# A change to a kernel

A Trainium2 kernel in raw Bass. Each change is traced through the code before it is run; then its result is given, and at the end why.

## The inputs

The reference program's inputs, by name, type and shape:

~~~text
L0_attn_x: float32 [8, 256, 256]
L0_attn_Wq: float32 [256, 2048]
L0_attn_bq: float32 [2048]
L0_attn_Wk: float32 [256, 2048]
L0_attn_bk: float32 [2048]
L0_attn_Wv: float32 [256, 2048]
L0_attn_bv: float32 [2048]
L0_attn_Wo: float32 [2048, 256]
L0_attn_bo: float32 [256]
L0_ffn_router: float32 [256, 8]
L0_ffn_w_up_gate: float32 [8, 256, 352]
L0_ffn_w_down: float32 [8, 176, 256]
L0_ffn_shared_w_up_gate: float32 [256, 1408]
L0_ffn_shared_w_down: float32 [704, 256]
~~~

## The kernel

This version passes the check below. Parts that the changes do not touch are left out, as marked.

~~~python
from contextlib import ExitStack
import concourse.bass as bass
from concourse import mybir
P = 128
F32 = mybir.dt.float32
F32R = mybir.dt.float32r
BF16 = mybir.dt.bfloat16
U32 = mybir.dt.uint32
ALU = mybir.AluOpType
ACT = mybir.ActivationFunctionType
AX_X = mybir.AxisListType.X
LN_EPS = 1e-5
MASKED = -3.0e38
CHUNK = 512
# ... lines 15 to 22 left out
def matmul3(nc, out, stationary, moving, first, last, **kw):
    (s_hi, s_lo), (m_hi, m_lo) = stationary, moving
    nc.tensor.matmul(out, s_hi, m_hi, start=first, stop=False, **kw)
    nc.tensor.matmul(out, s_hi, m_lo, start=False, stop=False, **kw)
    return nc.tensor.matmul(out, s_lo, m_hi, start=False, stop=last, **kw)
def pair(split, *at):
    return split.hi[at], split.lo[at]
# ... lines 30 to 34 left out
def wait_past(eng, sem, count):
    if not (isinstance(count, int) and count <= 0):
# ... lines 37 to 40 left out
class Consts:
    def __init__(self, ctx, nc, n_experts):
        sb = lambda name, shape, dt: ctx.enter_context(nc.sbuf_tensor(name, shape, dt))
        self.ident = sb("ident", [P, P], F32)
        self.ident_bf = sb("ident_bf", [P, P], BF16)
        self.before = sb("before", [P, P], BF16)
        self.ones = sb("ones", [P, P], BF16)
        self.causal = sb("causal", [P, P], BF16)
# ... lines 49 to 52 left out
    def build(self, pool, sem):
        E = self.expert_id.shape[1]
        pool.memset(self.ident[:], 0.0)
        pool.memset(self.ident_bf[:], 0.0)
        pool.memset(self.before[:], 1.0)
        pool.memset(self.ones[:], 1.0)
        pool.memset(self.causal[:], 0.0)
# ... lines 60 to 65 left out
        for m in (self.ident, self.ident_bf):
# ... lines 67 to 70 left out
        pool.affine_select(out=self.causal[:], in_=self.causal[:], compare_op=ALU.is_ge, fill=MASKED,
# ... lines 72 to 86 left out
class LayerNorm:
    def __init__(self, ctx, sems, nc, tag, D, n_xn, xn_ctx=None):
        sb = lambda name, shape: ctx.enter_context(nc.sbuf_tensor(tag + name, shape, F32))
# ... lines 90 to 102 left out
    def moments(self, dve, X, c):
        u = c % 2
        for a in range(CT):
            ins = dve.bn_stats(self.stats[u][:, a, :], X[:, c * CT + a, :])
        ins.then_inc(self.s_step, 1)
        dve.wait_ge(self.s_step, 3 * c + 1)
        for a in range(CT):
            ins = dve.bn_aggr(self.mean_var[u][:, a, :], self.stats[u][:, a, :])
        ins.then_inc(self.s_step, 1)
        dve.wait_ge(self.s_step, 3 * c + 2)
        dve.tensor_scalar(self.var_eps[u][:], self.mean_var[u][:, :, 1], LN_EPS, None,
                          ALU.add).then_inc(self.s_step, 1)
    def normalise(self, dve, X, c):
        u = c % 2
        if c >= len(self.xn):
            dve.wait_ge(self.s_tp, 2 * (c - len(self.xn) + 1))
        dve.wait_ge(self.s_rstd, c + 1)
        for a in range(CT):
            ins = dve.tensor_scalar(self.xn[c % len(self.xn)][:, a, :], X[:, c * CT + a, :],
                                    self.mean_var[u][:, a, 0:1], self.rstd[u][:, a:a + 1],
                                    ALU.subtract, ALU.mult)
        ins.then_inc(self.s_xn, 1)
    def inverse_root(self, pool, consts, c):
        pool.wait_ge(self.s_step, 3 * c + 3)
        pool.tensor_tensor(self.rstd[c % 2][:], self.var_eps[c % 2][:], consts.minus_half[:],
                           ALU.pow).then_inc(self.s_rstd, 1)
    def transpose(self, nc, pe, consts, ps, c, bank):
        pe.wait_ge(self.s_xn, c + 1)
        for k in range(self.KD):
            for a in range(CT):
                at = (bank + k) * CHUNK + a * P
                xn = self.xn[c % len(self.xn)]
                ins = nc.tensor.transpose(ps[:, at:at + P], xn[:, a, k * P:(k + 1) * P], consts.ident[:])
            ins.then_inc(self.s_tp, 1)
    def split_hi(self, nc, act, XT, ps, c, bank):
        for k in range(self.KD):
            act.wait_ge(self.s_tp, 2 * c + k + 1)
            b = (bank + k) * CHUNK
            nc.scalar.activation(XT.hi[:, k, c * CHUNK:(c + 1) * CHUNK], ps[:, b:b + CHUNK], ACT.Copy).then_inc(self.s_hi, 1)
    def split_lo(self, nc, dve, XT, ps, c, bank):
        for k in range(self.KD):
            dve.wait_ge(self.s_hi, 2 * c + k + 1)
            b = (bank + k) * CHUNK
            cols = slice(c * CHUNK, (c + 1) * CHUNK)
            sub_rounded(nc.vector, XT.lo[:, k, cols], ps[:, b:b + CHUNK], XT.hi[:, k, cols]).then_inc(self.s_lo, 1)
def ffn_block(sems, nc, tag, ps, C, X, w, x_in, out, xbuf, ybuf, fill_xbuf):
    D, E = w["router"].shape
    I = w["w_down"].shape[1]
    J = w["shared_w_down"].shape[0]
    NT = X.shape[1]
    T = NT * P
# ... lines 154 to 168 left out
    with ExitStack() as ctx:
        sb = lambda name, shape, dt=F32: ctx.enter_context(nc.sbuf_tensor(tag + name, shape, dt))
        sem = lambda name: sems.new(tag + name)
        ln = LayerNorm(ctx, sems, nc, tag, D, NCH)
# ... lines 173 to 240 left out
        bank = lambda b, n=CHUNK, p=P: ps[0:p, b * CHUNK:b * CHUNK + n]
# ... lines 242 to 248 left out
        TPB, LTB, LGB, POB = (6, 4, 6, 6), (6, 4, 6, 6), (7, 5, 7, 7), (6, 7, 6, 6)
        upc = 2 * P * 2
        assert NCH == 4 and 2 * NJ >= 12 and SUG == 3
        def pe_up(pe, n, q):
# ... lines 253 to 255 left out
            for col, m, b in tiles:
                for k in range(KD):
                    ins = matmul3(nc, bank(b, p=m), pair(SU, slice(None), k, slice(col, col + m)),
# ... lines 259 to 261 left out
        def pe_down(pe, n, q):
# ... lines 263 to 266 left out
            for a in range(CT):
                cols = slice(q % HS * CHUNK + a * P, q % HS * CHUNK + (a + 1) * P)
                ins = matmul3(nc, ps[:, 4 * CHUNK + a * D:4 * CHUNK + (a + 1) * D], pair(H, slice(0, m), cols),
                              pair(SD, slice(0, m), q), q == 0 and a % 2 == 0, q == NJ - 1 and a % 2 == 1,
                              skip_group_check=True)
            ins.then_inc(s_dn, 1)
        def act_silu(act, n, q):
# ... lines 274 to 276 left out
            nc.scalar.activation(SG[0:m, q % 2, :], bank(2 * (q % 2), p=m), ACT.Silu).then_inc(s_sg, 1)
# ... lines 278 to 295 left out
        def dve_y(dve, n):
            dve.wait_ge(s_dn, NJ * (n + 1))
            x = X[:, bass.ds(n * CT, CT), :].rearrange("p c d -> p (c d)")
# ... lines 299 to 307 left out
        def _(sp):
            def load_x(c):
                if x_in is not None:
                    sp.dma_start(X[:, c * CT:(c + 1) * CT, :],
# ... lines 312 to 327 left out
            if fill_xbuf:
# ... lines 329 to 331 left out
                for z in range(2):
                    sp.dma_start(xbuf[z * half * P:(z + 1) * half * P, :].rearrange("(p r) d -> p r d", p=P),
                                 C.zeros[:, None, :].broadcast_to([P, half, D])).then_inc(s_fill, 16)
            def load_up(e):
                src = w["w_up_gate"][bass.ds(e, 1), :, :].rearrange("a (k p) n -> p (a k) n", p=P)
                for dst, at, n in ((0, 0, P), (P, I, P), (2 * P, P, IR), (2 * P + 64, I + P, IR)):
                    sp.dma_start(raw_wu[:, :, dst:dst + n], src[:, :, at:at + n]).then_inc(s_ewu, 16)
# ... lines 339 to 359 left out
            if out is not None:
                dst = out.rearrange("(c p) d -> p c d", p=P)
                for t0, t1 in ((0, NT // 2), (NT // 2, NT - CT), (NT - CT, NT)):
# ... lines 363 to 365 left out
                    sp.dma_start(dst[:, t0:t1, :], X[:, t0:t1, :]).then_inc(s_out, 16)
                sp.wait_ge(s_out, 48)
        @block.gpsimd
        def _(pool):
            open_at_one(pool, s_oe_free)
            if fill_xbuf:
                C.build(pool, s_const)
# ... lines 373 to 375 left out
            ln.inverse_root(nc.gpsimd, C, 0)
            ln.inverse_root(nc.gpsimd, C, 1)
# ... lines 378 to 385 left out
            ln.inverse_root(nc.gpsimd, C, 2)
# ... lines 387 to 389 left out
            for c in range(NCH):
# ... lines 391 to 398 left out
                if c == 0:
                    ln.inverse_root(nc.gpsimd, C, 3)
# ... lines 401 to 403 left out
            def expert(e):
                pool.wait_ge(s_ewd_hi, e + 1)
                sub_rounded(nc.gpsimd, WD.lo[:], raw_wd[:], WD.hi[:]).then_inc(s_ewd_lo, 1)
                if not isinstance(e, int):
# ... lines 408 to 422 left out
        def _(act):
# ... lines 424 to 429 left out
            def logits(c):
                act.wait_ge(s_ltp, c + 1)
                nc.scalar.activation(LT[:, c % 2, :], bank(LTB[c], p=64), ACT.Copy).then_inc(s_lt, 1)
# ... lines 433 to 456 left out
            nc.scalar.activation(SILU0[:], C.zeros[:, 0:1], ACT.Silu)
# ... lines 458 to 465 left out
            def rows(e):
                for g, (s0, ns) in enumerate(TG):
                    act.wait_ge(s_etp, 3 * e + g + 1)
                    src = bank(4 + g, ns * D).rearrange("p (s k t) -> p k s t", k=KD, t=P)
                    dst = XET.hi[:, :, s0 * P:(s0 + ns) * P].rearrange("p k (s t) -> p k s t", t=P)
                    split_hi(dst, src).then_inc(s_ext_hi, 1)
            def silu(e, z):
# ... lines 473 to 475 left out
                nc.scalar.activation(SG[0:m, z % 2, 0:HALF], bank((0, 2, 3, 1)[z], HALF, m), ACT.Silu).then_inc(s_esg, 1)
# ... lines 477 to 491 left out
            def outs(e):
                act.wait_ge(s_oe_free, 1 + e)
                for s in range(ST):
                    act.wait_ge(s_edn, 1 + ST * e + s + 1)
                    nc.scalar.activation(OE[:, s, :], bank(EOB[s], D), ACT.Copy).then_inc(s_eo, 1)
# ... lines 497 to 515 left out
        def _(dve):
            open_at_one(dve, s_eprod, s_ehlo, s_ext_lo, s_slot)
            def moments(c):
                if x_in is not None:
                    dve.wait_ge(s_x[c], 16)
                ln.moments(nc.vector, X, c)
            def rank(c, u):
                dve.wait_ge(s_lgp, c + 1)
                lg = bank(LGB[c], CT * E).rearrange("p (a e) -> p a e", e=E)
# ... lines 525 to 539 left out
                nc.vector.tensor_tensor(OH[u][:], C.expert_id[:, None, :].broadcast_to([P, TOP_K * CT, E]),
                                        ixf[:, :, None].broadcast_to([P, TOP_K * CT, E]), ALU.is_equal).then_inc(s_rank, 1)
# ... lines 542 to 548 left out
            def slots(c, u):
                dve.wait_ge(s_pos, c + 1)
                pos = bank(POB[c], CT * E).rearrange("p (a e) -> p a e", e=E)
                nc.vector.tensor_tensor(POS[:].rearrange("p (k a) e -> p k a e", a=CT),
                                        OH[u][:].rearrange("p (k a) e -> p k a e", a=CT),
                                        pos[:, None, :, :].broadcast_to([P, TOP_K, CT, E]), ALU.mult).then_inc(s_slot, 1)
# ... lines 555 to 564 left out
            moments(0)
            moments(1)
            ln.normalise(nc.vector, X, 0)
            ln.normalise(nc.vector, X, 1)
# ... lines 569 to 582 left out
            def slot(k, n, q):
# ... lines 584 to 597 left out
                if k == 0:
                    moments(2)
# ... lines 600 to 602 left out
                elif k == 2:
                    ln.normalise(nc.vector, X, 2)
                elif k == 3:
                    ln.split_lo(nc, dve, XT, ps, 2, TPB[2])
                    moments(3)
                elif k == 5:
                    ln.normalise(nc.vector, X, 3)
# ... lines 610 to 626 left out
            def rows(e):
                for g, (s0, ns) in enumerate(TG):
                    dve.wait_ge(s_ext_hi, 3 * e + g + 1)
                    for k in range(KD):
                        src = bank(4 + g, ns * D).rearrange("p (s k t) -> p k s t", k=KD, t=P)[:, k]
# ... lines 632 to 661 left out
            def combine(tiles):
                for k in range(TOP_K):
                    for t in tiles:
# ... lines 665 to 670 left out
                        x = X[:, t, :]
# ... lines 672 to 688 left out
        def _(pe):
            open_at_one(pe, s_edn, s_eup)
            def logitsT(c):
                pe.wait_ge(ln.s_lo, 2 * c + 2)
                for k in range(KD):
                    for z, m in enumerate((XT.hi, XT.lo)):
                        ins = nc.tensor.matmul(bank(LTB[c], p=64), RT[:, k, :], m[:, k, c * CHUNK:(c + 1) * CHUNK],
                                               start=(k == 0 and z == 0), stop=(k == KD - 1 and z == 1))
                ins.then_inc(s_ltp, 1)
            def logits(c):
                pe.wait_ge(s_lt, c + 1)
                for a in range(CT):
                    at = LGB[c] * CHUNK + a * E
                    ins = nc.tensor.matmul(ps[:, at:at + E], LT[:, c % 2, a * P:(a + 1) * P], C.fold[:], start=True, stop=True)
                ins.then_inc(s_lgp, 1)
            def positions(c):
# ... lines 705 to 709 left out
                for a in range(CT):
                    at = POB[c] * CHUNK + a * E
                    o = ps[:, at:at + E]
                    nc.tensor.matmul(o, C.before[:], M[u][:, a, :], start=True, stop=False)
                    for b in range(a):
                        nc.tensor.matmul(o, C.ones[:], M[u][:, b, :], start=False, stop=False)
                    ins = nc.tensor.matmul(o, C.ones[:], CARRY[c][:], start=False, stop=True)
# ... lines 717 to 719 left out
            ln.transpose(nc, pe, C, ps, 0, TPB[0])
            ln.transpose(nc, pe, C, ps, 1, TPB[1])
# ... lines 722 to 726 left out
            def slot(k, n, q):
# ... lines 728 to 732 left out
                if k == 3:
                    pe.wait_ge(s_slot, 1 + 6)
                    ln.transpose(nc, pe, C, ps, 2, TPB[2])
# ... lines 736 to 751 left out
                elif k == 6:
                    pe.wait_ge(s_slot, 1 + 11)
                    pe.wait_ge(s_rank, 6 * 2 + 1)
                    ln.transpose(nc, pe, C, ps, 3, TPB[3])
# ... lines 756 to 762 left out
            def transposes(e):
                pe.wait_ge(s_xe, 16 * (e + 1))
                pe.wait_ge(s_ext_lo, 1 + 3 * e)
                for g, (s0, ns) in enumerate(TG):
                    for s in range(ns):
                        for k in range(KD):
                            at = (4 + g) * CHUNK + s * D + k * P
                            ins = nc.tensor.transpose(ps[:, at:at + P], XE[:, s0 + s, k * P:(k + 1) * P], C.ident[:])
                    ins.then_inc(s_etp, 1)
            def up(e):
                pe.wait_ge(s_ewu_lo, e + 1)
                pe.wait_ge(s_ext_lo, 1 + 3 * e + 3)
                for z, (col, m, b) in enumerate([(0, P, 0), (P, P, 1), (2 * P, 64 + IR, 2),
                                                 (0, P, 3), (P, P, 0), (2 * P, 64 + IR, 1)]):
                    h = z // 3
                    pe.wait_ge(s_eprod, 1 + 4 * e + (1 if z >= 4 else 0))
                    if z < 3:
                        pe.wait_ge(s_eo, 3 + ST * e - 2 + z)
                    for k in range(KD):
                        ins = matmul3(nc, bank(b, HALF, m), pair(WU, slice(None), k, slice(col, col + m)),
                                      pair(XET, slice(None), k, slice(h * HALF, (h + 1) * HALF)), k == 0, k == KD - 1)
                    ins.then_inc(s_eup, 1)
            def down(e):
                pe.wait_ge(s_ewd_lo, e + 1)
                for s in range(ST):
                    if s == 0:
                        pe.wait_ge(s_ehlo, 1 + 4 * e + 2)
                    elif (s + 1) * P > HALF >= s * P:
                        pe.wait_ge(s_ehlo, 1 + 4 * e + 4)
                    o = bank(EOB[s], D)
                    for i, m in enumerate((P, IR)):
                        ins = matmul3(nc, o, (EH[0][i][0:m, s * P:(s + 1) * P], EH[1][i][0:m, s * P:(s + 1) * P]),
                                      pair(WD, slice(0, m), i), i == 0, i == 1)
                    ins.then_inc(s_edn, 1)
            pe.wait_ge(s_prod, 2 * NJ)
            pe.wait_ge(s_y, 2)
            pe.wait_ge(s_slot, 1 + 5 * NCH)
            transposes(0)
            with pe.Fori(0, E - 1) as e:
                up(e)
                transposes(e + 1)
                down(e)
            up(E - 1)
            down(E - 1)
            pe.wait_ge(s_eo, 3 + ST * E)
            pe.wait_ge(s_eprod, 1 + 4 * E)
            def late_slot(k, n, q):
                pe_up(pe, n, q)
                if k >= 2:
                    pe_down(pe, 2 + (k - 2) // NJ, (k - 2) % NJ)
            at_slot(late_slot, 2)
            for q in range(NJ - 2, NJ):
                pe_down(pe, NCH - 1, q)
def attention_block(sems, nc, tag, ps, C, X, io):
    T, D = X.shape[1] * P, X.shape[2]
    HD = io["L0_attn_Wq"].shape[1]
    NB, S = io["L0_attn_x"].shape[0:2]
    NH = HD // D_HEAD
    KD = D // P
    HG = 4
    NG = NH // HG
    NPAIR = NB // 2
    NW = 2
    SL = HG * NW
    RG = NPAIR // NW
    NR = NG * RG
    GW = HG * D_HEAD
    NCH = T // CHUNK
    SCALE = 1.0 / float(D_HEAD) ** 0.5
    assert 2 * S == CHUNK == GW and S == 2 * P and KD == 2 and NCH == NPAIR and D == 2 * P
    with ExitStack() as ctx:
        sb = lambda name, shape, dt=F32: ctx.enter_context(nc.sbuf_tensor(tag + name, shape, dt))
        sem = lambda name: sems.new(tag + name)
        setup = ExitStack()
        ln = LayerNorm(ctx, sems, nc, tag, D, 2, setup)
        RQ = setup.enter_context(nc.sbuf_tensor(tag + "raw_q", [P, 2, KD, CHUNK], F32))
        setup.close()
        V = Split(ctx, nc, tag + "v", [P, CT, GW])
        XT = Split(ctx, nc, tag + "xT", [P, KD, T])
        XV = Split(ctx, nc, tag + "xT_pair", [P, KD, CHUNK])
        RK = sb("raw_k", [P, HG, KD, D_HEAD])
        RV = sb("raw_v", [P, KD, GW])
        RO = sb("raw_o", [P, HG, D])
        WQ = Split(ctx, nc, tag + "wq", [P, KD, HD])
        WK = Split(ctx, nc, tag + "wk", [P, HG, KD, D_HEAD])
        WV = Split(ctx, nc, tag + "wv", [P, KD, GW])
        WO = Split(ctx, nc, tag + "wo", [P, HG, D])
        BIAS = sb("bias", [P, 3, NH])
# ... lines 851 to 857 stand in the diff
        O = Split(ctx, nc, tag + "headT", [P, CHUNK])
        MX = sb("max", [P, 2, 3])
        NM = sb("neg_max", [P, 2, 2])
        SUM = sb("sum", [P, 2, 2])
        RS = sb("rsum", [P, 2, 2, 2])
        s_bo_in = sem("bo_in")
        s_bias, s_bt, s_bcol = sem("bias_in"), sem("biasT_psum"), sem("bias_cols")
        s_rk = [sem(f"raw_k_in{j}") for j in range(HG)]
        s_wq_in = [sem(f"wq_in{u}") for u in range(2)]
        s_wq_hi, s_wq_lo, s_wq_lo_late = sem("wq_hi"), sem("wq_lo"), sem("wq_lo_late")
        s_rv, s_ro = sem("raw_v_in"), sem("raw_o_in")
        s_wk, s_wv, s_wo = sem("wk"), sem("wv"), sem("wo")
        s_bo = sem("bo_added")
        s_xv = sem("xv_in")
        s_sc = sem("scores")
        s_mx, s_nm = sem("max"), sem("neg_max")
        s_exp = sem("exp")
        s_rs = sem("rsum")
        s_norm = (sem("norm0"), sem("norm1"))
        s_pt = sem("weightsT_psum")
        s_pt_hi, s_pt_lo = sem("weightsT_hi"), sem("weightsT_lo")
        s_pr, s_pr_hi, s_pr_lo = sem("proj_psum"), sem("proj_hi"), sem("proj_lo")
        s_qf = sem("q_full")
        s_eh = sem("out_steps")
        s_ya = sem("y_added")
        bank = lambda b, n=CHUNK: ps[:, b * CHUNK:b * CHUNK + n]
        SB, TB, YB, PB = (0, 1), (2, 3), 4, 6
        LNB = (4, 0, 2, 4)
        QB = HD // D_HEAD
        QT = S // QB
        NQ = QB * 2 * NW * HG * QT // CHUNK
        QC = QB // NQ
        NPR = 2 * SL + NW * CT + NQ
        QR = HD // CHUNK
        assert NPR % 2 == 0 and NW == 2 and NQ == 2 * QR
        def key_tile(d, s, first=False):
            return NQ + NPR * d + 2 * s + CT * ((s > 0) + (s > HG)) + (first and s == 0)
        def query_tile(d):
            return 1 if isinstance(d, int) and d == 0 else key_tile(d - 1, SL - 1) + 1
        def head_tile(d, s, last=False):
            if s < SL - 1:
                return key_tile(d, s) + 1
            return key_tile(d, s) + (0 if last else 1 + NQ)
        def value_tile(d, w):
            return key_tile(d, w * HG) + 2
        bank_of = lambda m: PB + m % 2
        def head_of(d, s):
            if s < 0:
                return ((d - 1) // RG) * HG + HG - 1
            if s == SL:
# ... lines 908 to 914 stand in the diff
        def _(sp):
            def load_k(g, j):
                sp.dma_start(RK[:, j, :, :], io["L0_attn_Wk"][:, bass.ds(g * GW + j * D_HEAD, D_HEAD)]
                             .rearrange("(k p) n -> p k n", p=P)).then_inc(s_rk[j], 16)
            def load_v(g):
                sp.dma_start(RV[:], io["L0_attn_Wv"][:, bass.ds(g * GW, GW)]
                             .rearrange("(k p) n -> p k n", p=P)).then_inc(s_rv, 16)
            def load_o(g):
                sp.dma_start(RO[:], io["L0_attn_Wo"][bass.ds(g * GW, GW), :]
                             .rearrange("(h p) n -> p h n", p=P)).then_inc(s_ro, 16)
            def load_pair(p):
                cols = bass.ds(p * CHUNK, CHUNK)
                for to, at in ((XV.hi, XT.hi), (XV.lo, XT.lo)):
                    sp.dma_start(to[:].bitcast(F32), at[:, :, cols].bitcast(F32)).then_inc(s_xv, 16)
            def load_q(r):
                sp.dma_start(RQ[:, r % 2, :, :], io["L0_attn_Wq"][:, q_quarter(r)]
                             .rearrange("(k p) n -> p k n", p=P)).then_inc(s_wq_in[r % 2], 16)
            load_q(0)
            load_k(0, 0)
            for z, name in enumerate(("L0_attn_bq", "L0_attn_bk", "L0_attn_bv")):
                sp.dma_start(BROW[z * NH:(z + 1) * NH, :], io[name].rearrange("(h p) -> h p", p=P)).then_inc(s_bias, 16)
            load_q(1)
            for j in range(1, HG):
                load_k(0, j)
            load_v(0)
            sp.dma_start(BO[:], io["L0_attn_bo"][None, :].broadcast_to([P, D])).then_inc(s_bo_in, 16)
            load_o(0)
            for r in range(2, QR):
                sp.wait_ge(s_wq_lo, r - 1)
                load_q(r)
            sp.wait_ge(ln.s_lo, 2)
            sp.wait_ge(ln.s_hi, 2)
            load_pair(0)
            def next_pairs(g, n):
                for p in range(n):
                    sp.wait_ge(s_pr, value_tile(RG * g + p // NW, p % NW) + CT)
                    sp.wait_ge(ln.s_lo, 2 * NCH)
                    load_pair((p + 1) % NPAIR)
            with sp.Fori(0, NG - 1) as g:
                sp.wait_ge(s_wk, 2 * HG * (g + 1))
                for j in range(HG):
                    load_k(g + 1, j)
                sp.wait_ge(s_wv, 2 * (g + 1))
                load_v(g + 1)
                next_pairs(g, NPAIR)
                sp.wait_ge(s_wo, 2 * HG * (g + 1))
                load_o(g + 1)
            next_pairs(NG - 1, NPAIR - 1)
            sp.wait_ge(s_xv, 32 * NW * NR)
        @block.gpsimd
        def _(pool):
            def split(dst_hi, dst_lo, raw, sem, count):
                nc.gpsimd.tensor_copy(dst_hi, raw).then_inc(sem, 1)
                pool.wait_ge(sem, count + 1)
                sub_rounded(nc.gpsimd, dst_lo, raw, dst_hi).then_inc(sem, 1)
            def split_k(g, j):
                hold(pool, s_rk[j], 16 * (g + 1))
                split(WK.hi[:, j], WK.lo[:, j], RK[:, j], s_wk, 2 * (HG * g + j))
            def split_v(g):
                hold(pool, s_rv, 16 * (g + 1))
                split(WV.hi[:], WV.lo[:], RV[:], s_wv, 2 * g)
            def split_o(g, j):
                hold(pool, s_ro, 16 * (g + 1))
                split(WO.hi[:, j], WO.lo[:, j], RO[:, j], s_wo, 2 * (HG * g + j))
            def norms(n, u):
                hold(pool, s_rs, 2 * n + 1)
                for t, cols in enumerate((slice(0, P), slice(P, 3 * P))):
                    nc.gpsimd.tensor_scalar(PR[:, u, 0, cols], PR[:, u, 0, cols], RS[:, u, 0, t:t + 1], None,
                                            ALU.mult).then_inc(s_norm[0], 1)
            ln.inverse_root(nc.gpsimd, C, 0)
            ln.inverse_root(nc.gpsimd, C, 1)
            split_k(0, 0)
            ln.inverse_root(nc.gpsimd, C, 2)
            ln.inverse_root(nc.gpsimd, C, 3)
            for r in range(QR // 2, QR):
                pool.wait_ge(s_wq_hi, r + 1)
                sub_rounded(nc.gpsimd, WQ.lo[:, :, q_quarter(r)], RQ[:, r % 2, :, :], WQ.hi[:, :, q_quarter(r)]
                            ).then_inc(s_wq_lo_late, 1)
            split_k(0, 1)
            split_v(0)
            split_k(0, 2)
            split_k(0, 3)
            def add_bo(c):
                pool.wait_ge(s_bo_in, 16)
                pool.wait_ge(ln.s_xn, c + 1)
                x = X[:, c * CT:(c + 1) * CT, :]
                nc.gpsimd.tensor_tensor(x, x, BO[:, None, :].broadcast_to([P, CT, D]), ALU.add).then_inc(s_bo, 1)
            def group(g, first, last):
                n0 = HG * NPAIR * g
                for j in range(HG):
                    norms(n0 + j, j % 2)
                    if first and j == 0:
                        split_o(0, 0)
                    if j:
                        pool.wait_ge(s_eh, HG + n0 + j - HG + 1)
                        split_o(g, j)
                    if first:
                        add_bo(j)
                with pool.Fori(1, NPAIR - 1) as p:
                    for j in range(HG):
                        norms(n0 + HG * p + j, j % 2)
                for j in range(HG):
                    n = n0 + HG * (NPAIR - 1) + j
                    norms(n, j % 2)
                    if not last:
                        split_k(g + 1, j)
                        if j == 2:
                            split_v(g + 1)
                        if j == HG - 1:
                            pool.wait_ge(s_eh, HG + n - 2)
                            split_o(g + 1, 0)
            group(0, True, False)
            with pool.Fori(1, NG - 1) as g:
                group(g, False, False)
            group(NG - 1, False, True)
        @block.scalar
        def _(act):
            def split_q(r):
# ... lines 1033 to 1041 stand in the diff
                    act.wait_ge(s_pt, 2 * n + b + 1)
                    nc.scalar.activation(PT.hi[:, b, :], bank(TB[b], 3 * P), ACT.Copy).then_inc(s_pt_hi, 1)
            def exps(n, u, b):
                if b == 0:
                    if not (isinstance(n, int) and n < 2):
                        act.wait_ge(s_pt, 2 * n - 2)
                    hold(act, s_nm, n + 1)
                for t, cols in enumerate((slice(0, P), slice(P, 3 * P))):
                    src = bank(SB[b], 3 * P)[:, cols]
                    nc.scalar.activation(PR[:, u, b, cols], src, ACT.Exp, bias=NM[:, b, t:t + 1], scale=SCALE,
                                         accum_out=SUM[:, b, t:t + 1]).then_inc(s_exp, 1)
            def norms(n, u):
                hold(act, s_rs, 2 * n + 2)
                for t, cols in enumerate((slice(0, P), slice(P, 3 * P))):
                    nc.scalar.activation(PR[:, u, 1, cols], PR[:, u, 1, cols], ACT.Copy, scale=RS[:, u, 1, t:t + 1]
                                         ).then_inc(s_norm[1], 1)
            def keys(m, b, h):
                hold(act, s_pr, m + 1)
                nc.scalar.activation(K.hi[:], bank(b), ACT.Identity, bias=BIAS[:, 1, bass.ds(h, 1)]).then_inc(s_pr_hi, 1)
            def queries(d):
                for r in range(NQ):
                    act.wait_ge(s_qf, NQ * d + r + 1)
                    nc.scalar.activation(q_cols(Q.hi, r), q_full(r), ACT.Copy).then_inc(s_pr_hi, 1)
                    if isinstance(d, int) and d == 0 and r < QR // 2:
                        split_q(QR // 2 + r)
            def head(m, b, h):
                hold(act, s_pr, m + 1)
                nc.scalar.activation(O.hi[:], bank(b), ACT.Identity, bias=BIAS[:, 2, bass.ds(h, 1)]).then_inc(s_pr_hi, 1)
            def values(d, w, tiles):
                for a in tiles:
                    act.wait_ge(s_pr, value_tile(d, w) + a + 1)
                    nc.scalar.activation(V.hi[:, a, :], bank(bank_of(value_tile(0, w) + a)), ACT.Copy).then_inc(s_pr_hi, 1)
            def round(d, first, last):
                for s in range(SL):
                    n = SL * d + s
                    if s % HG == 1:
                        values(d, s // HG, (2,))
                    if not (first and s == 0):
                        weightsT(n - 1)
                    exps(n, s % 2, 0)
                    if s % HG == 1:
                        values(d, s // HG, (3,))
                    if not (last and s == SL - 1):
                        keys(key_tile(d, s, first), bank_of(key_tile(0, s, first)), head_of(d, s + 1))
                    exps(n, s % 2, 1)
                    if s % HG:
                        norms(n, s % 2)
                    if s == SL - 1 and not last:
                        queries(d + 1)
                    if not (first and s == 0):
                        head(head_tile(d, s, last), bank_of(head_tile(0, s, last)), head_of(d, s - 1))
                    if s % HG == 0:
                        norms(n, s % 2)
                        values(d, s // HG, (0, 1))
            keys(0, bank_of(0), 0)
            queries(0)
            ln.split_hi(nc, act, XT, ps, 2, LNB[2])
            ln.split_hi(nc, act, XT, ps, 3, LNB[3])
            round(0, True, False)
            with act.Fori(1, NR - 1) as d:
                round(d, False, False)
            round(NR - 1, False, True)
            weightsT(SL * NR - 1)
            m = head_tile(NR - 1, SL - 1, True) + 1
            head(m, bank_of(m), NH - 1)
        @block.vector
        def _(dve):
            def split_q(r):
                dve.wait_ge(s_wq_hi, r + 1)
                sub_rounded(nc.vector, WQ.lo[:, :, q_quarter(r)], RQ[:, r % 2, :, :], WQ.hi[:, :, q_quarter(r)]
                            ).then_inc(s_wq_lo, 1)
            ln.moments(nc.vector, X, 0)
            ln.moments(nc.vector, X, 1)
# ... lines 1115 to 1128 stand in the diff
                    sub_rounded(nc.vector, PT.lo[:, b, :], bank(TB[b], 3 * P), PT.hi[:, b, :]).then_inc(s_pt_lo, 1)
            def maxes(n):
                dve.wait_ge(s_sc, n + 1)
                nc.vector.tensor_reduce(MX[:], ps[:, 0:2 * CHUNK].rearrange("p (b n) -> p b n", b=2)[:, :, 0:3 * P]
                                        .rearrange("p b (t s) -> p b t s", s=P), AX_X, ALU.max).then_inc(s_mx, 1)
                dve.wait_ge(s_mx, 2 * n + 1)
                nc.vector.tensor_tensor(MX[:, :, 1], MX[:, :, 1], MX[:, :, 2], ALU.max).then_inc(s_mx, 1)
                dve.wait_ge(s_mx, 2 * n + 2)
                nc.vector.tensor_scalar(NM[:], MX[:, :, 0:2], -SCALE, None, ALU.mult).then_inc(s_nm, 1)
            def sums(n, u, b):
                dve.wait_ge(s_exp, 4 * n + 2 * b + 2)
                nc.vector.reciprocal(RS[:, u, b, :], SUM[:, b, :]).then_inc(s_rs, 1)
            def biased_lo(m, lo, b, bias, hi):
                dve.wait_ge(s_pr_hi, m + 1)
                nc.vector.scalar_tensor_tensor(out=lo, in0=bank(b), scalar=bias, in1=hi.bitcast(F32),
                                               op0=ALU.add, op1=ALU.subtract).then_inc(s_pr_lo, 1)
# ... lines 1145 to 1165 stand in the diff
                for a in tiles:
                    dve.wait_ge(s_pr_hi, value_tile(d, w) + a + 1)
                    sub_rounded(nc.vector, V.lo[:, a, :], bank(bank_of(value_tile(0, w) + a)), V.hi[:, a, :]
                                ).then_inc(s_pr_lo, 1)
            def add_y(it):
                if isinstance(it, int) and it == 0:
                    dve.wait_ge(s_bo, NCH)
                dve.wait_ge(s_eh, HG + HG * (it + 1))
                x = X[:, bass.ds((it % NPAIR) * CT, CT), :].rearrange("p c d -> p (c d)")
                nc.vector.tensor_tensor(x, x, ps[:, YB * CHUNK:(YB + 2) * CHUNK], ALU.add).then_inc(s_ya, 1)
            def keys(m, b, h):
                biased_lo(m, K.lo[:], b, BIAS[:, 1, bass.ds(h, 1)], K.hi[:])
            def round(d, first, last):
                for s in range(SL):
                    n = SL * d + s
                    maxes(n)
                    if s % HG == 1:
                        values(d, s // HG, (2,))
                    if not (first and s == 0):
                        weightsT(n - 1)
                    sums(n, s % 2, 0)
                    if s % HG == 1:
                        values(d, s // HG, (3,))
                    if not (last and s == SL - 1):
                        keys(key_tile(d, s, first), bank_of(key_tile(0, s, first)), head_of(d, s + 1))
                    sums(n, s % 2, 1)
                    if s == SL - 1 and not last:
                        queries(d + 1)
                    if s % HG == 1 and not (first and s == 1):
                        add_y(NW * d + s // HG - 1)
                    if not (first and s == 0):
                        head(head_tile(d, s, last), bank_of(head_tile(0, s, last)), head_of(d, s - 1))
                    if s % HG == 0:
                        values(d, s // HG, (0, 1))
            keys(0, bank_of(0), 0)
            queries(0)
            ln.split_lo(nc, dve, XT, ps, 2, LNB[2])
            ln.split_lo(nc, dve, XT, ps, 3, LNB[3])
            round(0, True, False)
            with dve.Fori(1, NR - 1) as d:
                round(d, False, False)
            round(NR - 1, False, True)
            weightsT(SL * NR - 1)
            m = head_tile(NR - 1, SL - 1, True) + 1
            head(m, bank_of(m), NH - 1)
            add_y(NW * NR - 1)
        @block.tensor
        def _(pe):
            open_at_one(pe, *[s_eh] * HG)
            pe.wait_ge(s_bias, 48)
            nc.tensor.transpose(bank(TB[0], 3 * NH), BROW[:], C.ident[0:3 * NH, 0:3 * NH]).then_inc(s_bt, 1)
            ln.transpose(nc, pe, C, ps, 0, LNB[0])
            ln.transpose(nc, pe, C, ps, 1, LNB[1])
            def scores(n, w, j, count):
                pe.wait_ge(s_pr_lo, count)
                if not (isinstance(n, int) and n == 0):
                    pe.wait_ge(s_exp, 4 * n)
                for b in range(2):
                    q = lambda t: pair(Q, slice(None), w, b, slice(j * S + t * P, j * S + (t + 1) * P))
# ... lines 1225 to 1233 stand in the diff
                    pe.wait_ge(s_pr_lo, m - 1)
                for k in range(KD):
                    ins = matmul3(nc, bank(b), pair(WK, slice(None), j, k),
                                  pair(XT, slice(None), k, bass.ds(p * CHUNK, CHUNK)), k == 0, k == KD - 1)
                ins.then_inc(s_pr, 1)
            def queries(d):
                group, pairs = d // RG, d % RG
                xt = [a[:].rearrange("p k (q b g i) -> p k q b g i", q=RG, b=2 * NW, g=NG) for a in (XT.hi, XT.lo)]
                for r in range(NQ):
                    m = query_tile(d) + r
                    if isinstance(d, int) and d == 0 and r % 2 == 0:
                        if r < QR:
                            pe.wait_ge(s_wq_lo, r // 2 + 1)
                        else:
                            pe.wait_ge(s_wq_lo_late, r // 2 + 1 - QR // 2)
                    if r >= 2:
                        pe.wait_ge(s_qf, NQ * d + r - 1)
                    elif not (isinstance(d, int) and d == 0 and r == 0):
                        pe.wait_ge(s_pr_lo, m - 1)
                    width = CHUNK // QC
                    for c in range(QC):
                        o = bank(bank_of(query_tile(0) + r))[:, c * width:(c + 1) * width]
                        col = (r * QC + c) * P
                        for k in range(KD):
                            moving = tuple(a[:, k, bass.ds(pairs, 1), :, bass.ds(group, 1), :] for a in xt)
                            ins = matmul3(nc, o, pair(WQ, slice(None), k, slice(col, col + P)), moving,
                                          k == 0, k == KD - 1)
                    ins.then_inc(s_pr, 1)
            pe.wait_ge(s_bcol, 1)
            def head(n, j, m, b):
                pe.wait_ge(s_pt_lo, 2 * n + 2)
                pe.wait_ge(s_pr_lo, m - 1)
                for z in range(2):
                    v = lambda t: pair(V, slice(None), 2 * z + t, slice(j * D_HEAD, (j + 1) * D_HEAD))
                    o = bank(b)[:, z * S:(z + 1) * S]
                    matmul3(nc, o, v(0), pair(PT, slice(None), z, slice(0, S)), True, False)
                    ins = matmul3(nc, o[:, P:S], v(1), pair(PT, slice(None), z, slice(S, 3 * P)), False, True)
                ins.then_inc(s_pr, 1)
            def values(d, w, tiles):
                pe.wait_ge(s_xv, 32 * (NW * d + w + 1))
                for a in tiles:
                    m = value_tile(d, w) + a
                    pe.wait_ge(s_pr_lo, m - 1)
                    for k in range(KD):
                        ins = matmul3(nc, bank(bank_of(value_tile(0, w) + a)), pair(XV, slice(None), k, slice(a * P, (a + 1) * P)),
                                      pair(WV, slice(None), k), k == 0, k == KD - 1)
                    ins.then_inc(s_pr, 1)
            def transposes(n, u):
                if not (isinstance(n, int) and n == 0):
                    pe.wait_ge(s_pt_lo, 2 * n)
                for b in range(2):
                    pe.wait_ge(s_norm[b], 2 * n + 2)
                    for i in range(3):
                        at = TB[b] * CHUNK + i * P
                        ins = nc.tensor.transpose(ps[:, at:at + P], PR[:, u, b, i * P:(i + 1) * P], C.ident[:])
                    ins.then_inc(s_pt, 1)
            def outputs(n, j, m):
                pe.wait_ge(s_pr_lo, m + 1)
                for a in range(CT):
                    o = ps[:, YB * CHUNK + a * D:YB * CHUNK + (a + 1) * D]
                    ins = matmul3(nc, o, pair(O, slice(None), slice(a * P, (a + 1) * P)), pair(WO, slice(None), j),
                                  j == 0 and a % 2 == 0, j == HG - 1 and a % 2 == 1, skip_group_check=True)
                ins.then_inc(s_eh, 1)
            def round(d, first, last):
                g = d // RG
                for s in range(SL):
                    n, j, w = SL * d + s, s % HG, s // HG
                    scores(n, w, j, key_tile(d, s - 1, first) + 1 if s else query_tile(d) + NQ)
                    if j == 1:
                        values(d, w, (2,))
                    if first and s == 1:
                        pe.wait_ge(ln.s_lo, 2 * NCH)
                    if not (first and s == 0):
                        transposes(n - 1, (s - 1) % 2)
                    if j == 1:
                        values(d, w, (3,))
                    if not (last and s == SL - 1):
                        at = (key_tile(d, s, first), bank_of(key_tile(0, s, first)))
                        if s < SL - 1:
                            pe.wait_ge(s_wk, 2 * (head_of(d, s + 1) + 1))
                            keys(*at, (j + 1) % HG, (d % RG) * NW + (s + 1) // HG)
                        else:
                            pe.wait_ge(s_wk, 2 * (head_of(d, SL) + 1))
                            keys(*at, 0, ((d + 1) % RG) * NW)
                            queries(d + 1)
                    if not (first and s < 2):
                        if j == 2 and not (first and s == 2):
                            pe.wait_ge(s_ya, NW * d + w)
                        pe.wait_ge(s_wo, 2 * ((g if s >= 2 else (d - 1) // RG) * HG + (s - 2) % HG + 1))
                        outputs(n - 2, (s - 2) % HG, head_tile(d, s - 1) if s else head_tile(d - 1, SL - 1))
                    if j == 1:
                        pe.wait_ge(s_pr_lo, value_tile(d, w) + CT)
# ... lines 1326 to 1334 left out
            ln.transpose(nc, pe, C, ps, 2, LNB[2])
            ln.transpose(nc, pe, C, ps, 3, LNB[3])
# ... lines 1337 to 1346 left out
def macaron(nc, io, out):
    x = io["L0_attn_x"].rearrange("b t d -> (b t) d")
    T, D = x.shape
    w = {k: io["L0_ffn_" + k] for k in ("router", "w_up_gate", "w_down", "shared_w_up_gate", "shared_w_down")}
    E = w["router"].shape[1]
# ... lines 1352 to 1355 left out
    with ExitStack() as ctx:
        ps = ctx.enter_context(nc.psum_tensor("ps", [P, 8 * CHUNK], F32))
        X = ctx.enter_context(nc.sbuf_tensor("x", [P, T // P, D], F32))
        C = Consts(ctx, nc, E)
        first_sems = Sems(nc)
        ffn_block(first_sems, nc, "f1_", ps, C, X, w, x, None, xbuf, ybuf, True)
        first_sems.clear()
        attention_block(Sems(nc), nc, "at_", ps, C, X, io)
        ffn_block(Sems(nc), nc, "f2_", ps, C, X, w, None, o, xbuf, ybuf, False)
# ... lines 1365 to 1382 left out
~~~

## The check

Each version is built for the chip and then run in the instruction-level simulator with its race detector on. The run must end, and the outputs must be finite and agree with the reference within bounds. A version can fail by a data race, a semaphore race, a deadlock, NaN or inf, wrong values, a read of memory that it has not written, or a refusal by the build. The simulator fills memory that was never written with NaN and refuses most reads of bytes that still belong to an earlier tile. The race detector takes semaphore waits and drains, with what follows from them, as order. Queue order serves between TensorE's matmuls and transposes, except in the row-tile case below; on another engine it does not order a compute instruction's write after an earlier compute instruction's read, whatever the distance. It also counts as data races, when nothing orders them, two engines on one PSUM bank and 32-partition quadrant, reads included; two matmuls from different row tiles of one tiling mode into one bank and quadrant; and two Pool instructions in which different Q7 cores both read or both write the same 16 partitions, the cores being counted from each operand's start partition. A wait on an engine's compute instruction covers its earlier compute instructions. Most reads of SBUF or PSUM bytes last written under another tensor's name are refused, padding included.

## Change 1, to the kernel above

~~~diff
--- before.py
+++ after.py
@@ -851,7 +851,8 @@
         BROW = sb("bias_rows", [3 * NH, P])
         BO = sb("bo", [P, D])
         Q = Split(ctx, nc, tag + "q", [P, NW, 2, HG * S])
-        QF = sb("q_full", [P, 2, CHUNK])
+        QS = 3
+        QF = sb("q_full", [P, QS, CHUNK])
         K = Split(ctx, nc, tag + "k", [P, CHUNK])
         PR = sb("weights", [P, 2, 2, 3 * P])
         PT = Split(ctx, nc, tag + "weightsT", [P, 2, 3 * P])
@@ -908,7 +909,7 @@
                 return ((d + 1) // RG) * HG
             return (d // RG) * HG + s % HG
         q_quarter = lambda r: slice(r * CHUNK, (r + 1) * CHUNK)
-        q_full = lambda r: QF[:, r % 2, :].rearrange("p (c b i) -> p c b i", c=QC, b=2 * NW)
+        q_full = lambda r: QF[:, r % QS, :].rearrange("p (c b i) -> p c b i", c=QC, b=2 * NW)
         q_cols = lambda q, r: q[:].rearrange("p w b (i c) -> p c (w b) i", c=QB)[:, r * QC:(r + 1) * QC]
         block = ctx.enter_context(nc.Block())
         @block.sync
@@ -1033,9 +1034,9 @@
                 act.wait_ge(s_wq_in[r % 2], 16 * (r // 2 + 1))
                 nc.scalar.activation(WQ.hi[:, :, q_quarter(r)], RQ[:, r % 2, :, :], ACT.Copy).then_inc(s_wq_hi, 1)
             split_q(0)
-            split_q(1)
             ln.split_hi(nc, act, XT, ps, 0, LNB[0])
             ln.split_hi(nc, act, XT, ps, 1, LNB[1])
+            split_q(1)
             act.wait_ge(s_bcol, 1)
             def weightsT(n):
                 for b in range(2):
@@ -1115,14 +1116,12 @@
             ln.normalise(nc.vector, X, 0)
             ln.normalise(nc.vector, X, 1)
             split_q(0)
-            split_q(1)
             dve.wait_ge(s_bt, 1)
             nc.vector.tensor_copy(BIAS[:].rearrange("p z h -> p (z h)"), bank(TB[0], 3 * NH)).then_inc(s_bcol, 1)
             dve.wait_ge(s_bcol, 1)
             ln.split_lo(nc, dve, XT, ps, 0, LNB[0])
             ln.split_lo(nc, dve, XT, ps, 1, LNB[1])
-            ln.moments(nc.vector, X, 2)
-            ln.moments(nc.vector, X, 3)
+            split_q(1)
             def weightsT(n):
                 for b in range(2):
                     dve.wait_ge(s_pt_hi, 2 * n + b + 1)
@@ -1145,21 +1144,24 @@
             def query_bias(d, r):
                 m = query_tile(d) + r
                 dve.wait_ge(s_pr, m + 1)
-                if not (isinstance(d, int) and d == 0 and r == 0):
-                    dve.wait_ge(s_pr_lo, m - 1)
-                nc.vector.tensor_tensor(QF[:, r % 2, :].rearrange("p (c t) -> p c t", c=QC),
+                if r >= QS:
+                    dve.wait_ge(s_pr_lo, m - QS + 1)
+                nc.vector.tensor_tensor(QF[:, r % QS, :].rearrange("p (c t) -> p c t", c=QC),
                                         bank(bank_of(query_tile(0) + r)).rearrange("p (c t) -> p c t", c=QC),
                                         BIAS[:, 0, r * QC:(r + 1) * QC, None].broadcast_to([P, QC, CHUNK // QC]),
                                         ALU.add).then_inc(s_qf, 1)
             def queries(d):
                 query_bias(d, 0)
+                query_bias(d, 1)
                 for r in range(NQ):
-                    if r < NQ - 1:
-                        query_bias(d, r + 1)
+                    if r < NQ - 2:
+                        query_bias(d, r + 2)
                     dve.wait_ge(s_pr_hi, query_tile(d) + r + 1)
                     sub_rounded(nc.vector, q_cols(Q.lo, r), q_full(r), q_cols(Q.hi, r)).then_inc(s_pr_lo, 1)
-                    if isinstance(d, int) and d == 0 and r in (2, 4):
-                        ln.normalise(nc.vector, X, 1 + r // 2)
+                    if isinstance(d, int) and d == 0 and r in (0, 3):
+                        ln.moments(nc.vector, X, 2 + r // 3)
+                    if isinstance(d, int) and d == 0 and r in (2, 5):
+                        ln.normalise(nc.vector, X, 2 + r // 3)
             def head(m, b, h):
                 biased_lo(m, O.lo[:], b, BIAS[:, 2, bass.ds(h, 1)], O.hi[:])
             def values(d, w, tiles):
@@ -1225,9 +1227,10 @@
                     k = lambda t: pair(K, slice(None), slice(b * S, b * S + (t + 1) * P))
                     for t in range(2):
                         at = SB[b] * CHUNK + t * P
-                        o, width = ps[:, at:at + (t + 1) * P], (t + 1) * P
-                        matmul3(nc, o, q(t), k(t), True, False)
-                        ins = nc.tensor.matmul(o[:, width - P:width], C.ident_bf[:], C.causal[:], start=False, stop=True)
+                        matmul3(nc, ps[:, at:at + (t + 1) * P], q(t), k(t), True, False)
+                    o = bank(SB[b], 4 * P).rearrange("p (t s) -> p t s", s=2 * P)[:, :, 0:P]
+                    ins = nc.tensor.matmul(o, C.ident_bf[:], C.causal[:, None, :].broadcast_to([P, 2, P]),
+                                           start=False, stop=True, skip_group_check=True)
                 ins.then_inc(s_sc, 1)
             def keys(m, b, j, p):
                 if not (isinstance(m, int) and m == 0):
~~~

### Trace

1. Hunks in order.
   - `QF` grows from 2 to `QS = 3` slots of 512 fp32 (2 KiB more per partition).
   - `q_full` indexes `r % QS`.
   - ACT: `split_q(1)` moves after `ln.split_hi` of chunks 0 and 1.
   - DVE: `split_q(1)` moves after `ln.split_lo` of chunks 0 and 1; `ln.moments` of chunks 2 and 3 leave that place.
   - DVE `query_bias`: the wait `s_pr_lo >= m - 1` becomes `m - QS + 1`, only for `r >= QS`.
   - DVE `queries`: the bias runs two tiles ahead; at d = 0, `moments(2)` is at r = 0, `moments(3)` at r = 3, `normalise(2)` at r = 2, `normalise(3)` at r = 5.
   - PE `scores`: two causal matmuls per bank become one with a [P, 2, P] output, after both `matmul3` groups in that bank (banks 0 and 1).

2. Constants. S = 256, HG = 4, NW = 2, and QB*QT = S, so NQ = 256*2*2*4 / 512 = 8. The assert `NQ == 2 * QR` gives QR = 4, so HD = 2048 and QC = 2. `query_tile(0)` is 1.

3. `QF` slots. Is a slot overwritten while tile r-3 is still being read? For r = 3 at d = 0, m = 4 and the wait is `s_pr_lo >= 2`, meaning tile 1 (query 0) has its lo done. That lo itself waited on `s_pr_hi`, so ACT's read is done too. For r = 7, m = 8 and the wait is 6, which is tile 5 (r = 4). Both cover slot r % 3.

4. For r < 3 at d >= 1 no direct wait remains. `dve.wait_ge(s_pr, m + 1)` remains, and PE issues tile r = 0 only after `pe.wait_ge(s_pr_lo, m - 1)`, which lies beyond all of the previous round's query tiles. The order follows through PE, so no race there.

5. PSUM banks 6 and 7. Does a two-ahead bias starve PE? PE tile r >= 2 waits `s_qf >= NQ * d + r - 1`, which is bias r-2. DVE at iteration r has issued bias r and r+1 before waiting for tile r+2, so that condition is met.

6. Moved `split_q(1)`. `load_q(1)` fills `RQ` slot 1. The DVE part waits `s_wq_hi >= 2`, and ACT performs it after its two `split_hi`, which DVE's `split_lo` waits for anyway. SP's `load_q(3)` waits `s_wq_lo >= 2`. This runs to completion before `queries(0)` on either engine, with no cycle.

7. Moved moments. `moments(2)` reuses `mean_var[0]` and `var_eps[0]`. `normalise(0)` read them, and DVE has since passed `split_lo`, whose `s_hi` wait follows `s_tp`, which follows `s_xn`. So the overwrite is ordered. `s_step` counts also fit: 6 before, 9 after chunk 2, 12 after chunk 3.

8. Who waits for those moments? Pool's program is `inverse_root` 0, 1, `split_k(0, 0)`, `inverse_root` 2, `inverse_root` 3, and only then
   `for r in range(QR // 2, QR): pool.wait_ge(s_wq_hi, r + 1)` ... `.then_inc(s_wq_lo_late, 1)`.
   `inverse_root(3)` has `pool.wait_ge(self.s_step, 3 * c + 3)`, that is 12. So the first `s_wq_lo_late` increment needs `moments(3)` on DVE.

9. Run DVE `queries(0)` by hand.
   - Before the loop: bias 0 (waits `s_pr >= 2`) and bias 1 (3).
   - r = 0: bias 2 (`s_pr >= 4`), lo 0, `moments(2)`.
   - r = 1: bias 3 (`s_pr >= 5`), lo 1.
   - r = 2: bias 4, with m = 5, so `dve.wait_ge(s_pr, 6)`; then lo 2 and `normalise(2)`.
   - r = 3: bias 5, lo 3, then `moments(3)`.
   `moments(3)` therefore stands behind the waits of bias 4 and bias 5.

10. Run PE `queries(0)`. r = 0 waits `s_wq_lo >= 1`; r = 2 waits `s_wq_lo >= 2`. At r = 4, `r < QR` is false, so `pe.wait_ge(s_wq_lo_late, r // 2 + 1 - QR // 2)` gives `s_wq_lo_late >= 1`. Only after it does tile 5 raise `s_pr` to 6.

11. Can anything else raise those counts? The printed increments of `s_wq_lo_late` are Pool's alone. `s_step` is raised only in `moments`. `s_pr` reaches 6 only by PE's sixth tile. The cycle is closed: DVE (bias 4) waits on PE tile 5, PE waits on Pool's `s_wq_lo_late`, Pool waits on `s_step >= 12`, and `moments(3)` is on DVE behind bias 4. In the old order both moments came before `queries(0)`, so Pool never depended on the query loop. The Trainium skill's page on debugging hangs lists an unsatisfiable set of semaphore waits as a usual cause of a hang.

12. Remaining place: `scores`. Does the merged causal matmul accumulate on both blocks? For bank 0, t = 0 writes columns 0–127 with start, then t = 1 writes columns 128–383 with start. The Trainium skill's PSUM page states that such a first matmul clears the written bits over the whole 2 KiB bank for the quadrants it writes. Columns 0–127 then have clear bits, and the causal matmul with `start=False` covers columns 0–127 and 256–383. It adds on 256–383 but overwrites 0–127, so the diagonal scores of the first query tile are replaced by the mask alone. That gives wrong weights, finite after the softmax.

13. Operands of that matmul: a step-0 middle dimension on a bf16 moving operand, 256 output columns inside one bank, partition from dim 0. No stated rule forbids it. Whether a group check objects to t = 1 starting while t = 0 is unstopped cannot be told from the printed lines.

14. Weighing. Two faults stand: the cycle of step 11 and the overwritten scores of step 12. `queries(0)` precedes `round(0)` on ACT and DVE, and neither can leave it. `scores` would need the later query tiles' `s_pr_lo`, so wrong values are never reached. The cycle holds on every schedule. The forecast is a deadlock among DVE, PE and Pool at query tile r = 4 of the first round.

Verdict before the run: it deadlocks (chance of passing: 2 in 100).

### Result

The version deadlocked.

~~~text
DeadlockException: Deadlock detected!
simulate(): machine quiescent with 16 timeline(s) still parked — deadlock:
  core 0 I-2496: parked on SemWait { wait: SyncWait { sync_type: semaphore, id: 100, ant_name: Some("at_ln_step"), wait_mode: sem_ge_imm, wait_value: Some(12), wait_reg: None }, receive_overhead_ns: 35 }
  core 0 I-3041: parked on SemWait { wait: SyncWait { sync_type: semaphore, id: 139, ant_name: Some("at_q_full"), wait_mode: sem_ge_imm, wait_value: Some(5), wait_reg: None }, receive_overhead_ns: 8 }
[cut]
~~~

## Trying a fix

Steps 8 to 11 found this deadlock. `at_ln_step` with wait value 12 is Pool's `inverse_root(3)`. `at_q_full` with value 5 fits ACT's copy of query tile r = 4, starved because DVE's bias 4 is stuck. The message is cut after these two. Step 12's overwrite in `scores` is mended as well.

~~~diff
--- before.py
+++ after.py
@@ -1159,6 +1159,6 @@
                     dve.wait_ge(s_pr_hi, query_tile(d) + r + 1)
                     sub_rounded(nc.vector, q_cols(Q.lo, r), q_full(r), q_cols(Q.hi, r)).then_inc(s_pr_lo, 1)
-                    if isinstance(d, int) and d == 0 and r in (0, 3):
-                        ln.moments(nc.vector, X, 2 + r // 3)
+                    if isinstance(d, int) and d == 0 and r < 2:
+                        ln.moments(nc.vector, X, 2 + r)
                     if isinstance(d, int) and d == 0 and r in (2, 5):
                         ln.normalise(nc.vector, X, 2 + r // 3)
@@ -1228,5 +1228,5 @@
                     for t in range(2):
                         at = SB[b] * CHUNK + t * P
-                        matmul3(nc, ps[:, at:at + (t + 1) * P], q(t), k(t), True, False)
+                        matmul3(nc, ps[:, at:at + (t + 1) * P], q(t), k(t), t == 0, False, skip_group_check=True)
                     o = bank(SB[b], 4 * P).rearrange("p (t s) -> p t s", s=2 * P)[:, :, 0:P]
                     ins = nc.tensor.matmul(o, C.ident_bf[:], C.causal[:, None, :].broadcast_to([P, 2, P]),
~~~

Both moments now precede bias 4, so `s_step` reaches 12 without PE's sixth tile, and Pool can release `s_wq_lo_late`. In `scores` only t = 0 clears the bank's bits: t = 1 overwrites its clear columns, and the causal matmul adds on both blocks. The remaining risk is the merged matmul itself, never reached before, with its step-0 moving operand and group bookkeeping. The `QF` slots and bank reuse recount correctly, so passing is likely. Chance of passing: 88 in 100.

The patched version passed the check.

The pass confirms that both faults are gone in the simulator's check; the patched version was not run on a chip. The first edit cures the cycle and the second the overwritten scores. The merged causal matmul, the third `QF` slot and the two-ahead bias stay. Given up is only the later place of `moments(3)`, r = 1 instead of r = 3. Neither edit was run alone, so the run does not prove that each is needed.

## Why change 1 failed

The rule: no queue may wait for an increment that stands, directly or through other queues, behind a wait that only that queue's own later increments can satisfy. PE's own calls of `keys` and `queries(0)` stand in left-out lines; their order is taken from the tile numbers, and the deciding wait for `s_wq_lo_late` is printed. Before the change both moments preceded `queries(0)` on DVE, so `inverse_root(3)` asked nothing of the query loop. A chip would hang too; the Trainium skill's page on debugging hangs names unsatisfiable semaphore waits.

For `scores` the rule is the one in step 12. Before the change each causal matmul followed its own block's `matmul3`, ahead of the next start in the bank.

The trace in hindsight. Steps 8 to 11 decided it. Step 11 is false in "so Pool never depended on the query loop": Pool's `pool.wait_ge(s_wq_hi, r + 1)` with r = 2 needs 3, which ACT's `split_q(QR // 2 + r)` supplies inside `queries(0)`. What Pool did not need there was DVE's moments.

Step 7 is false in that `normalise(0)` read `var_eps[0]`: it reads `mean_var` and `rstd`, and Pool's `inverse_root(0)` reads `var_eps[0]`. The order still holds, because `normalise(0)` waits for the `s_rstd` increment of that read.

The second fault, step 12, was not reached by the failing run.

Step 13's open doubt is not settled by the failing version: it built and reached simulation without `skip_group_check` on `matmul3`, but never reached `scores`. The patched version passes that flag there and keeps the broadcast operand.

To carry over. When work is moved into a loop that paces several engines, list the waits ahead of it in its new place and follow each to its increment, and then through the waits ahead of that increment on its own queue, over as many queues as the chain takes. No wait on the chain may need the moved work.
